# A change to a kernel

A Trainium2 kernel in raw Bass. Each change is traced through the code before it is run; then its result is given, and at the end why.

## The inputs

From the reference program:

~~~python
kernel_name = 'mk_seq_postln_d2_jaxref_r8_2f73bf'
~~~

The reference program's inputs, by name, type and shape:

~~~text
L0_attn_x: float32 [4, 1024, 128]
L0_attn_w_qkv: float32 [128, 384]
L0_attn_b_qkv: float32 [384]
L0_attn_w_proj: float32 [128, 128]
L0_attn_b_proj: float32 [128]
L0_ffn_Wr: float32 [128, 8]
L0_ffn_br: float32 [8]
L0_ffn_W1: float32 [8, 128, 512]
L0_ffn_b1: float32 [8, 512]
L0_ffn_W2: float32 [8, 512, 128]
L0_ffn_b2: float32 [8, 128]
L1_attn_Wq: float32 [128, 128]
L1_attn_bq: float32 [128]
L1_attn_Wk: float32 [128, 128]
L1_attn_bk: float32 [128]
L1_attn_Wv: float32 [128, 128]
L1_attn_bv: float32 [128]
L1_attn_Wo: float32 [128, 128]
L1_attn_bo: float32 [128]
L1_ffn_router_w: float32 [32, 128]
L1_ffn_router_bias: float32 [32]
L1_ffn_gate_w: float32 [32, 128, 128]
L1_ffn_up_w: float32 [32, 128, 128]
L1_ffn_down_w: float32 [32, 128, 128]
L1_ffn_sgate_w: float32 [512, 128]
L1_ffn_sup_w: float32 [512, 128]
L1_ffn_sdown_w: float32 [128, 512]
~~~

## The kernel

This version passes the check below. Parts that the changes do not touch are left out, as marked.

~~~python
import numpy as np
from collections import deque, namedtuple
from contextlib import ExitStack
import concourse.bass as bass
from concourse import mybir
fp32 = mybir.dt.float32
bf16 = mybir.dt.bfloat16
i32 = mybir.dt.int32
u32 = mybir.dt.uint32
ALU = mybir.AluOpType
ACT = mybir.ActivationFunctionType
AX = mybir.AxisListType
P = 128
BATCH, SEQ, C = 4, 1024, 128
N = BATCH * SEQ
TILES = N // P
TB = SEQ // P
HALF = 512
# ... lines 19 to 22 left out
CAP = int(np.ceil(1.2 * N / E0))
# ... lines 24 to 30 left out
PLACE_AT, GATE_AT, WIDE = C, C + 1, C + 2
OUT_OF_RANGE = 1.0e6
GH = 4
STEPS = BATCH * HEADS // GH
PROD = 3 * 3 * HD
# ... lines 36 to 41 stand in the diff
    return np.array([start * start ** i for i in range(HEADS)], np.float32)
class Order:
    def __init__(self, engine, sem, base=0):
        self.engine, self.sem, self.base, self.count = engine, sem, base, 0
    def done(self, instruction):
        self.count += 1
        instruction.then_inc(self.sem, 1)
        self.engine.wait_ge(self.sem, self.base + self.count)
class Later:
    def __init__(self, engine, sem, count=0):
        self.engine, self.sem, self.count = engine, sem, count
# ... lines 53 to 83 left out
    def sb(self, name, shape, dt=fp32):
        return self.ctx.enter_context(self.nc.sbuf_tensor(name, shape, dt))
    def sem(self, name):
        taken = self.ctx.enter_context(self.nc.semaphore(name))
        self.sems.append(taken)
        return taken
def tiles(i, n=TB):
    return bass.ds(i * n, n)
def stage_setup(nc, G, I):
    with ExitStack() as ctx:
        M = Mem(nc, ctx)
        filled, shaped = M.sem("filled"), M.sem("shaped")
        G.spent = M.sems
        with nc.Block() as block:
            @block.gpsimd
            def _(pool):
# ... lines 100 to 106 left out
                pool.iota(G.place_of1[:], pattern=[[1, K1], [P * K1, TILES]], base=0, channel_multiplier=K1,
                          allow_small_or_imprecise_dtypes=True).then_inc(filled, 1)
                pool.iota(G.iota_e[:], pattern=[[1, E1]], base=0, channel_multiplier=0,
                          allow_small_or_imprecise_dtypes=True).then_inc(filled, 1)
                pool.iota(G.iota_eb[:], pattern=[[1, E1]], base=0, channel_multiplier=0,
                          allow_small_or_imprecise_dtypes=True).then_inc(filled, 1)
                pool.iota(G.iota_p[:], pattern=[[P, 2]], base=0, channel_multiplier=1,
                          allow_small_or_imprecise_dtypes=True).then_inc(filled, 1)
                pool.iota(G.lane_b[:], pattern=[[1, P]], base=0, channel_multiplier=0,
# ... lines 116 to 119 left out
                pool.affine_select(out=G.ident[:], in_=G.ident[:], compare_op=ALU.not_equal, fill=1.0,
                                   base=0, pattern=[[-1, P]], channel_multiplier=1).then_inc(shaped, 1)
                pool.affine_select(out=G.before_b[:], in_=G.before_b[:], compare_op=ALU.is_gt, fill=0.0,
                                   base=0, pattern=[[1, P]], channel_multiplier=-1).then_inc(shaped, 1)
                pool.wait_ge(shaped, 2)
def emit_clear(engine, dst, value, cleared):
    rows, width = dst.shape
    each = rows // P
    return engine.dma_start(dst.rearrange("(p s) c -> p s c", s=each),
                            value[:, None, :].to_broadcast([P, each, width])).then_inc(cleared, 16)
# ... lines 130 to 143 left out
    last = None
    for t in range(TB):
        last = dve.tensor_scalar(out_tile(t), y(t), mv[:, t, 0:1], rstd[:, t:t + 1],
                                 ALU.subtract, ALU.mult)
# ... lines 148 to 151 left out
def stage_linear_attention(nc, G, I):
# ... lines 153 to 156 left out
    with ExitStack() as ctx:
        M = Mem(nc, ctx)
# ... lines 159 to 197 left out
        with nc.Block() as block:
            @block.sync
            def _(sp):
                sp.dma_start(xT[:], I["xT"][:, 0:SEQ]).then_inc(xT_here, 16)
                sp.dma_start(w_qkv[:], I["w_qkv"]).then_inc(weights, 16)
                sp.dma_start(bq[:], I["b_q_col"]).then_inc(weights, 16)
                sp.dma_start(bkv[:], I["b_kv"].to_broadcast([P, KV])).then_inc(weights, 16)
                sp.dma_start(head_mask[:], I["c_head_mask"]).then_inc(more_weights, 16)
                sp.dma_start(w_proj[:], I["w_proj"]).then_inc(more_weights, 16)
                sp.dma_start(bproj[:], I["b_proj"].to_broadcast([P, C])).then_inc(more_weights, 16)
                sp.dma_start(w_r[:], I["Wr"]).then_inc(more_weights, 16)
                sp.dma_start(b_r[:], I["br"].to_broadcast([P, E0])).then_inc(more_weights, 16)
                for b in range(BATCH):
                    sp.dma_start(G.x_rows[:, b * TB:(b + 1) * TB, :],
                                 I["x"][b * SEQ:(b + 1) * SEQ, :].rearrange("(t p) c -> p t c", p=P)).then_inc(x_here, 16)
                def load_xT(i):
                    sp.wait_ge(kv_done, i * 4)
                    sp.dma_start(xT[:], I["xT"][:, bass.ds(i * SEQ, SEQ)]).then_inc(xT_here, 16)
# ... lines 216 to 343 left out
            def _(pool):
# ... lines 345 to 347 left out
                for i in range(BATCH):
                    pool.tensor_tensor(G.x_rows[:, tiles(i), :], G.x_rows[:, tiles(i), :],
                                       bproj[:, None, :].to_broadcast([P, TB, C]), ALU.add).then_inc(xb_done, 1)
# ... lines 351 to 357 left out
            def _(dve):
# ... lines 359 to 364 left out
                def front(i):
# ... lines 366 to 369 left out
                    for b in range(4):
                        dve.wait_ge(kv_done, i * 4 + b + 1)
                        dve.tensor_tensor(kv[:, 2 * b:2 * b + 2, 0:KV],
                                          B[6 + b % 2][:].rearrange("p (t n) -> p t n", t=2),
                                          bkv[:, None, :].to_broadcast([P, 2, KV]), ALU.add).then_inc(kv_taken, 1)
# ... lines 375 to 389 left out
                def last(i):
                    dve.wait_ge(logits_psum, i + 1)
                    dve.tensor_tensor(G.logits0[:, tiles(i), :],
                                      B[7][:, 0:TB * E0].rearrange("p (t e) -> p t e", e=E0),
                                      b_r[:, None, :].to_broadcast([P, TB, E0]), ALU.add).then_inc(logits_done, 1)
# ... lines 395 to 455 left out
        self.row = M.sb(name + "_row", [P, TILES])
# ... lines 457 to 475 left out
        last = dve.tensor_tensor(R.onehot[:, k], R.G.iota_eb[:, None, 0:R.E].to_broadcast([P, TILES, R.E]),
                                 R.across(R.top_at_f[:, :, k]), ALU.is_equal)
# ... lines 478 to 497 left out
        last = dve.tensor_copy(R.by_expert[:, :, c * per:c * per + w],
                               total_bank[c][:, 0:w * R.E].rearrange("p (t e) -> p e t", e=R.E))
# ... lines 500 to 505 left out
        last = dve.tensor_tensor(R.position[:, c * per:c * per + w, :],
                                 before_bank[c][:, 0:w * R.E].rearrange("p (t e) -> p t e", e=R.E),
                                 R.by_expert[:, :, c * per:c * per + w].rearrange("p e t -> p t e"), ALU.add)
# ... lines 509 to 512 left out
def stage_route0(nc, G, I):
    BITS = 30
    with ExitStack() as ctx:
        M = Mem(nc, ctx)
# ... lines 517 to 530 left out
        row = M.sb("row_of", [P, K0, TILES])
# ... lines 532 to 542 left out
        with nc.Block() as block:
            @block.sync
            def _(sp):
                sp.dma_start(same_expert[:], I["c_same_expert"]).then_inc(loaded, 16)
                sp.dma_start(first_of[:], I["c_first_of"]).then_inc(loaded, 16)
                sp.dma_start(R.goes_on[:].rearrange("p e t -> p (e t)"),
                             I["c_goes_on"][:, 0:E0 * TILES].to_broadcast([P, E0 * TILES])).then_inc(loaded, 16)
# ... lines 550 to 582 left out
            def _(dve):
# ... lines 584 to 638 left out
                for k in range(K0):
# ... lines 640 to 644 left out
                    for half in range(HALVES):
                        t = slice(half * each, (half + 1) * each)
                        dve.tensor_tensor(in_lane[:, k, t, :], G.lane_b[:, None, :].to_broadcast([P, each, P]),
                                          lane[:, k, t, None].to_broadcast([P, each, P]), ALU.is_equal).then_inc(lanes_done, 1)
# ... lines 649 to 655 left out
def stage_experts0(nc, G, I, S):
    HC = H0 // P
    ST = SLOTS0 // P
    FIRST = min(SLOTS0, HALF)
    PARTS = ((0, FIRST), (FIRST, SLOTS0))
    RING = 3
    with ExitStack() as ctx:
        M = Mem(nc, ctx)
# ... lines 664 to 668 left out
        rows = [M.sb(f"rows_{v}", [P, ST, C]) for v in ring]
# ... lines 670 to 677 left out
        with nc.Block() as block:
# ... lines 679 to 689 left out
            def _(sp):
# ... lines 691 to 693 left out
                for e in range(E0):
# ... lines 695 to 702 left out
                    sp.dma_start(b2[u][:], I["b2"][e:e + 1, :].to_broadcast([P, C])).then_inc(w_here[u], 16)
# ... lines 704 to 713 left out
            def _(pe):
# ... lines 715 to 723 left out
                for e in range(E0):
# ... lines 725 to 727 left out
                    for c in range(HC):
# ... lines 729 to 733 left out
                        for n, (a, b) in enumerate(PARTS):
# ... lines 735 to 741 left out
                    for s in range(ST):
                        n, at = divmod(s * C, HALF)
                        for c in range(HC):
                            if s == 0:
                                pe.wait_ge(h_done, e * HC + c + 1)
                            mm = pe.matmul(B[6 + n][:, at:at + C], hT[:, c, s * P:(s + 1) * P], w2[u][:, c, :],
                                           start=(c == 0 and at == 0), stop=(c == HC - 1), skip_group_check=True)
                    mm.then_inc(y_psum, 1)
            @block.scalar
            def _(act):
                def copy(e):
                    act.wait_ge(xT_psum, e + 1)
                    for n, (a, b) in enumerate(PARTS):
# ... lines 755 to 757 left out
                for e in range(E0):
# ... lines 759 to 762 left out
                    for c in range(HC):
                        act.wait_ge(h_psum, e * HC + c + 1)
                        for n, (a, b) in enumerate(PARTS):
# ... lines 766 to 771 left out
            def _(dve):
                for e in range(E0):
# ... lines 774 to 778 left out
                    for n, (a, b) in enumerate(PARTS):
                        k = (b - a) // P
                        last = dve.tensor_tensor(y[u][:, a // P:b // P, :], B[6 + n][:, 0:b - a].rearrange("p (s c) -> p s c", c=C),
                                                 b2[u][:, None, :].to_broadcast([P, k, C]), ALU.add)
                    last.then_inc(y_done, 1)
LOAD_PARTS = 4
def emit_combine_load(sp, b, got, here, expert_out, choices):
    rows, part = SEQ * choices, SEQ * choices // LOAD_PARTS
    for q in range(LOAD_PARTS):
        t = slice(q * TB // LOAD_PARTS, (q + 1) * TB // LOAD_PARTS)
        sp.dma_start(got[:, t].rearrange("p t k c -> p t (k c)"),
                     expert_out[bass.ds(b * rows + q * part, part), :]
                     .rearrange("(t p k) c -> p t (k c)", p=P, k=choices)).then_inc(here, 16)
def emit_product(engine, b, got, gate, k):
    return engine.tensor_tensor(got[:, :, k, :], got[:, :, k, :], gate[:, tiles(b), k:k + 1].to_broadcast([P, TB, C]), ALU.mult)
def max_units():
    units = []
    for qt in range(TB):
        for seg in range(qt // 4 + 1):
            width = min(HALF, (qt + 1) * P - seg * HALF)
            heads = max(1, min(GH, HALF // width))
            if qt == 0:
                heads = 2
            units += [(qt, seg, h, heads, width) for h in range(0, GH, heads)]
    return units + ["maxima"]
EXP_UNITS = [(c, j) for c in range(2) for j in range(4 * c + 4)]
# ... lines 805 to 815 stand in the diff
    def next(self, by=1):
        b = self.buf + by
        return Step(self.n + by, b % BUFS, self.used + b // BUFS)
LOADS = 5 * 16
def emit_load_alibi(sp, G, I, s):
    sp.dma_start(G.ka[s.buf][ALIBI_AT:ALIBI_AT + 6].rearrange("r h n -> r (h n)"), I["c_alibi"][s.n]).then_inc(G.here[s.buf], 16)
def emit_load(sp, G, I, s):
# ... lines 823 to 826 left out
    for j in range(3):
        sp.dma_start(G.qa[s.buf][j * HD * 3:(j + 1) * HD * 3].rearrange("r h n -> r (h n)"),
                     q.rearrange("o i (d h) n -> (o d) i (h n)", d=HD)).then_inc(G.here[s.buf], 16)
    sp.dma_start(G.ka[s.buf][0:PROD].rearrange("r h n -> r (h n)"),
                 k.rearrange("o j (d h) n -> (o j d) (h n)", d=HD)[:, None, :].to_broadcast([3 * HD, 3, GH * SEQ])
                 ).then_inc(G.here[s.buf], 16)
DIRECT_LOADS = 18
def loads_until(s):
    return s.used * LOADS + LOADS + ((DIRECT_LOADS - 4) * 16 if s.buf == 0 else 0)
def emit_load_direct(sp, G, Q, which, part):
    heads = Q.parts[which][0:GH * HD, part, :]
    rows = (G.qa, G.ka)[which][0]
    for copy in range(3):
        first = (copy * 3 * HD + part) if which == 0 else (part * 3 * HD + copy)
        sp.dma_start(rows[first:first + 3 * HD - 2:3], heads).then_inc(G.here[0], 16)
def schedule(first, more, more2):
# ... lines 843 to 845 left out
    K = len(EXP_UNITS)
    share = [EVEN + min(HALF, (c + 1) * HALF - j * P) / HALF for c, j in EXP_UNITS[:K - 2]]
    upto = [round(len(work) * sum(share[:k]) / sum(share)) for k in range(K - 1)]
    for k in range(K):
# ... lines 850 to 854 left out
        if k == AT_OUT and not first:
# ... lines 856 to 858 left out
def step_plan():
    def flags(n):
        return n == 0, n + 1 < STEPS, n + 2 < STEPS
    count = lambda n: sum(map(len, schedule(*flags(n))))
    base = [len(MAX_UNITS) + EARLY]
    for n in range(STEPS):
        base.append(base[-1] + count(n))
    return flags, base
def run_steps(engine, body):
    flags, base = step_plan()
    for n in range(STEPS):
        body(Step(n, n % BUFS, n // BUFS), base[n], base[n] % 2, flags(n))
    return base[STEPS]
QUARTERS = 4
BATCH_SLOTS = QUARTERS * SLOTS
# ... lines 874 to 878 left out
FINISH = {0: LATER, 1: LATER, 2: AT_ONCE}
# ... lines 880 to 884 left out
def side_units():
    at = {}
    for b in range(BATCH):
# ... lines 888 to 890 left out
        if b:
            f, base = FINISH[b - 1], b * BATCH_SLOTS
# ... lines 893 to 902 left out
def out_numbers():
    flags, base = step_plan()
# ... lines 905 to 934 left out
        self.start0, self.start, self.row = M.sb("start0", [P, E1]), M.sb("start1", [P, E1]), M.sb("row1", [P, TB])
# ... lines 936 to 955 left out
def emit_chain_weights(sp, S, I):
# ... lines 957 to 959 left out
    for dst, name in ((S.b_v, "bv"), (S.b_o, "bo"), (S.b_r, "br1")):
        sp.dma_start(dst[:], I[name].to_broadcast(list(dst.shape))).then_inc(S.weights, 16)
    sp.dma_start(S.goes_on[:].rearrange("p e t -> p (e t)"),
                 I["c_goes_on1"].to_broadcast([P, E1 * TB])).then_inc(S.weights, 16)
# ... lines 964 to 978 left out
        mm = pe.matmul(bank, (S.w_q if kind == "q" else S.w_k)[:], S.xT[:, c * HALF:(c + 1) * HALF], start=True, stop=True)
# ... lines 980 to 1006 left out
        mm = pe.matmul(bank[:, TB * E1:2 * TB * E1], G.ones_b[:], flat, start=False, stop=True, skip_group_check=True)
# ... lines 1008 to 1059 left out
def emit_bias(pool, S, b):
    S.written(pool, ("turn_x", b, 1))
    pool.tensor_tensor(S.x(b), S.x(b), S.b_o[:, None, :].to_broadcast([P, TB, C]), ALU.add).then_inc(S.biased, 1)
# ... lines 1063 to 1078 left out
        last = dve.bn_stats(S.stats[:, t, :], Q.y(t))
    order.mark(last)
    order.ready()
def emit_combine0(pool, S, Q, b):
# ... lines 1083 to 1087 left out
    before = (b - 2) * 4
    pool.wait_ge(Q.summed, before + 1)
    pool.tensor_tensor(got[:, :, 0, :], got[:, :, 0, :], S.x(b), ALU.add).then_inc(Q.summed, 1)
    pool.wait_ge(Q.summed, before + 3)
# ... lines 1092 to 1098 left out
def emit_places1(pool, S, b, k, landed=None):
    G, u = S.G, k % 2
    source = scatter_source(S, b, k)
    before = b * (K1 // 2) + k // 2
# ... lines 1103 to 1108 left out
    elif before:
        pool.wait_ge(S.scattered[u], before * TB * 16)
# ... lines 1111 to 1122 left out
        last = dve.bn_stats(S.stats[:, t, :], y(t))
# ... lines 1124 to 1130 left out
        last = dve.bn_aggr(S.mv[:, t, :], S.stats[:, t, :])
# ... lines 1132 to 1138 left out
def emit_side_vector(dve, S, Q, unit):
# ... lines 1140 to 1142 left out
    if kind == "v":
        rows = Q.v_rows[b % 2]
# ... lines 1145 to 1155 left out
    elif kind == "logits":
        dve.tensor_tensor(S.logits[:], bank[:, 0:TB * E1].rearrange("p (t e) -> p t e", e=E1),
                          S.b_r[:, None, :].to_broadcast([P, TB, E1]), ALU.add).then_inc(S.side_read, 1)
def soften(dve, S, order, b):
# ... lines 1160 to 1163 left out
    dve.tensor_tensor(S.prob[:], S.logits[:], S.total[:, :, None].to_broadcast([P, TB, E1]), ALU.subtract).then_inc(S.exp_in, 1)
# ... lines 1165 to 1178 left out
        last = dve.max(S.top[:, t, :], S.prob[:, t, :])
# ... lines 1180 to 1184 left out
        last = dve.max_index(S.top_at[:, t, :], S.top[:, t, :], S.prob[:, t, :])
# ... lines 1186 to 1193 left out
        last = dve.tensor_tensor(S.onehot[:, k], S.G.iota_eb[:, None, :].to_broadcast(wide),
                                 S.top_at_f[:, :, k, None].to_broadcast(wide), ALU.is_equal)
# ... lines 1196 to 1200 left out
        last = dve.tensor_tensor(S.mask[:] if k == K1 - 1 else S.member[:], S.onehot[:, 0] if k == 1 else S.member[:],
                                 S.onehot[:, k], ALU.add)
# ... lines 1203 to 1208 left out
def place(dve, S, order, b):
# ... lines 1210 to 1220 left out
    order.mark(dve.tensor_tensor(S.by_expert[:], S.by_expert[:], S.start[:, :, None].to_broadcast([P, E1, TB]), ALU.add))
# ... lines 1222 to 1228 left out
def pick(dve, S, order, b):
# ... lines 1230 to 1239 left out
    order.mark(dve.tensor_tensor(G.gate1[:, tiles(b), :], S.top[:, :, 0:K1],
                                 S.total[:, :, None].to_broadcast([P, TB, K1]), ALU.mult))
    yield
    order.ready()
    for k in range(K1):
# ... lines 1245 to 1247 left out
        order.mark(dve.tensor_reduce(S.row[:], S.picked[:], AX.X, ALU.add))
        yield
        order.ready()
        dve.tensor_copy(G.to_row1[:, tiles(b), k], S.row[:]).then_inc(S.rows_ready, 1)
# ... lines 1252 to 1268 left out
class Qkv:
    def __init__(self, M):
        self.got = M.sb("got", [P, TB, K0, C])
        self.full = [M.sb("q_full", [P, SEQ]), M.sb("k_full", [P, SEQ])]
        self.parts = [M.sb("q_parts", [P, 3, SEQ], bf16), M.sb("k_parts", [P, 3, SEQ], bf16)]
        self.v_rows = [M.sb(f"v_rows{u}", [P, HEADS // GH, TB, GH, HD + 1]) for u in range(2)]
# ... lines 1275 to 1280 left out
        return self.got[:, t, 0, :]
def stage_attention(nc, G, I, S):
    with ExitStack() as ctx:
        M = Mem(nc, ctx)
        Q = Qkv(M)
# ... lines 1286 to 1302 stand in the diff
        Q.small_read = small_read
        SMALL, OUT = (4, 5), 6
        _, base_of = step_plan()
        def emit_max_rows(sp, s):
            sp.wait_ge(split, s.n + 1)
            for r in range(3):
                sp.dma_start(qa[s.buf][MAX_AT + r:MAX_AT + r + 1].rearrange("o h (t q) -> o (h t) q", q=P),
                             max_parts[:, r, :]).then_inc(max_here[s.buf], 16)
        with nc.Block() as block:
            @block.sync
            def _(sp):
                def keep_parts(b):
                    for j in range(3):
                        for s, store in enumerate((G.q_steps, G.k_steps)):
                            sp.wait_ge(Q.part_done[s], b * 3 + j + 1)
                            sp.dma_start(store[b * QUARTERS:(b + 1) * QUARTERS, j], Q.parts[s][:, j, :]).then_inc(Q.parts_kept, 16)
                def keep_alt(b):
# ... lines 1320 to 1324 left out
                    sp.dma_start(G.xT_dram[:, b * SEQ:(b + 1) * SEQ], S.xT[:]).then_inc(S.xT_kept, 16)
                for b in range(BUFS):
                    sp.dma_start(qa[b][ALIBI_AT:ALIBI_AT + 3].rearrange("r h n -> r (h n)"),
                                 I["c_alibi"][0, 3:6, :]).then_inc(ones_here, 16)
                for n in range(2):
                    emit_load_alibi(sp, G, I, Step(n, n, 0))
                for j in range(3):
                    for s in range(2):
                        sp.wait_ge(Q.part_done[s], j + 1)
                        emit_load_direct(sp, G, Q, s, j)
# ... lines 1335 to 1340 stand in the diff
                    b, quarter = divmod(s.n, QUARTERS)
                    if more2:
                        if not first:
                            sp.wait_ge(pv, s.n * SLOTS)
# ... lines 1345 to 1357 left out
            def _(pool):
                def gather(b, t):
                    if b and t == 0:
                        pool.wait_ge(S.scaled[0], b * TB)
                    for k in range(K0):
                        emit_gather0(pool, S, Q, b, t, k)
                for t in range(TB):
# ... lines 1365 to 1379 stand in the diff
                pool.wait_ge(blanked, BUFS)
                pool.wait_ge(S.weights, 11 * 16)
                emit_norm(pool, S, 0, 0)
                for t in range(TB):
                    gather(1, t)
                emit_norm(pool, S, 0, 1)
                def widen(n):
                    S.read_past(pool, ("v", n // QUARTERS, 1))
                    if n >= BUFS:
                        pool.wait_ge(pv, (n - BUFS + 1) * SLOTS)
                    pool.tensor_copy(v_wide[n % BUFS][:, :, :, PAD:PAD + HD + 1],
                                     Q.v_rows[n // QUARTERS % 2][:, n % QUARTERS]).then_inc(Q.widened, 1)
                def finish(b, r, g):
# ... lines 1393 to 1396 left out
                    if 0 <= r - f.scatter < f.paced:
                        if t == 0:
                            emit_places1(pool, S, b, k)
                        pool.wait_ge(exps, 2 * g)
                        emit_scatter1(pool, S, b, k, t)
                widen(0)
                for g in range(STEPS * SLOTS):
                    b, r = divmod(g, BATCH_SLOTS)
                    if r % SLOTS == 0 and g // SLOTS + 1 < STEPS:
                        widen(g // SLOTS + 1)
                    if b and r == BIAS_AT:
                        emit_bias(pool, S, b - 1)
                    if b + 1 < BATCH and r in REST_AT:
                        n = REST_AT.index(r)
                        (emit_rest if n < 2 else emit_last_part)(pool, S, Q, n % 2, b + 1)
                    if b + 2 < BATCH and GATHER_AT <= r < GATHER_AT + TB * K0:
# ... lines 1413 to 1415 left out
                        pool.wait_ge(exps, 2 * g)
# ... lines 1417 to 1420 left out
                        emit_norm(pool, S, 0, b + 2)
                    if b:
                        finish(b - 1, r, g)
                    if b >= 2:
# ... lines 1425 to 1436 stand in the diff
                    kind, ahead, u = what
                    bank = B[SMALL[odd]]
                    if number >= 2:
                        pe.wait_ge(small_read, number - 1)
# ... lines 1441 to 1444 left out
                    elif u == "maxima":
                        pe.wait_ge(small_read, number)
                        pe.wait_ge(neg_done, s.n + ahead + 1)
                        mm = pe.transpose(bank[0:TB * GH, 0:P], neg_max[:], G.ident[:])
                    else:
                        b = (s.buf + ahead) % BUFS
# ... lines 1451 to 1454 left out
                        for h in range(heads):
                            mm = pe.matmul(bank[:, h * width:(h + 1) * width], qa[b][0:ROWS_MAX, h0 + h, qt * P:(qt + 1) * P],
                                           ka[b][0:ROWS_MAX, h0 + h, seg * HALF:seg * HALF + width],
                                           start=(h == 0), stop=True, skip_group_check=True)
                        if seg * HALF + width == (qt + 1) * P:
                            for h in range(heads):
                                mm = pe.matmul(bank[:, (h + 1) * width - P:(h + 1) * width], ident_b[:], mask_q[:],
                                               start=False, stop=True, skip_group_check=True)
                    mm.then_inc(small, 1)
                def emit_scores(s, k, pair):
                    c, j = EXP_UNITS[k]
                    q0 = max(c * HALF, j * P)
                    if k or s.n:
# ... lines 1468 to 1484 stand in the diff
                            pe.wait_ge(out_read, s.n)
                    for h in range(GH):
                        mm = pe.matmul(B[OUT][32 * h:32 * (h + 1), q0 - c * HALF:HALF],
                                       v_wide[s.buf][:, j, h, PAD * (1 - c):PAD * (1 - c) + 32],
                                       probs[k % PRING][:, h, 0:(c + 1) * HALF - q0],
                                       start=(k == 0), stop=(k == SLOTS - 1), skip_group_check=True)
                    mm.then_inc(pv, 1)
                number = 0
                for s, units in ((Step(0, 0, 0), MAX_UNITS), (Step(1, 1, 0), MAX_UNITS[:EARLY])):
# ... lines 1494 to 1499 stand in the diff
                    for k, slot in enumerate(schedule(*flags)):
                        behind = []
                        if slot and slot[-1][2] == "maxima":
                            slot, behind = slot[:-1], slot[-1:]
                        apart = [slot[:len(slot) // 3], slot[len(slot) // 3:2 * len(slot) // 3], slot[2 * len(slot) // 3:]]
                        for part, pair in zip(apart, (0, 1, None)):
                            for what in part:
                                emit_small(base + n, (odd + n) % 2, s, what)
# ... lines 1508 to 1518 stand in the diff
                        if s.n * SLOTS + k in SIDE_AT:
# ... lines 1520 to 1526 stand in the diff
                act.wait_ge(S.weights, 11 * 16)
                act.wait_ge(Q.bias_scaled, 1)
                emit_scale(act, S, 0, 0, Q.y, 0, TB)
                for kind, c in QKV_UNITS:
# ... lines 1531 to 1535 left out
                def emit_out(n):
                    act.wait_ge(pv, (n + 1) * SLOTS)
# ... lines 1538 to 1540 left out
                def beside(g):
# ... lines 1542 to 1546 left out
                    if b + 1 < BATCH and r in PARTS_AT:
                        n = PARTS_AT.index(r)
# ... lines 1549 to 1555 left out
                def body(s, base, odd, flags):
                    for k in range(SLOTS):
                        c, j = EXP_UNITS[k]
                        q0 = max(c * HALF, j * P)
                        w = (c + 1) * HALF - q0
                        if k >= PRING or not flags[0]:
                            act.wait_ge(pv, s.n * SLOTS + k - PRING + 1)
                        for pair in range(2):
                            act.wait_ge(scores, s.n * (2 * SLOTS) + 2 * k + pair + 1)
                            act.activation(probs[k % PRING][:, 2 * pair:2 * pair + 2, 0:w],
# ... lines 1566 to 1572 stand in the diff
            @block.vector
            def _(dve):
                order = Later(dve, S.steps)
                queue = Queue()
                dve.memset(B[OUT], 0.0).then_inc(rows_done, 1)
# ... lines 1578 to 1581 left out
                for b in range(BUFS):
# ... lines 1583 to 1592 left out
                for c in range(2):
                    emit_side_vector(dve, S, Q, ("v", 0, c))
                dve.wait_ge(S.norm_done[0], 1)
                for q in range(TB // 2):
# ... lines 1597 to 1604 stand in the diff
                    bank = B[SMALL[odd]]
                    dve.wait_ge(small, number + 1)
                    if kind == "out":
                        v = bank.rearrange("p (t h c e) -> p t h c e", t=4, h=GH, c=2)
# ... lines 1609 to 1614 left out
                        for c in range(2):
                            last = dve.tensor_tensor(S.att[b % 2][:, 4 * c:4 * c + 4, g].rearrange("p t (h e) -> p t h e", h=GH),
                                                     v[:, :, :, c, 0:HD],
                                                     recip[:, :, :, c, None].to_broadcast([P, 4, GH, HD]), ALU.mult)
                        last.then_inc(small_read, 1)
                    elif u == "maxima":
                        order.done(dve.tensor_copy(max_parts[:, 0, :], bank[0:TB * GH, 0:P]))
                        dve.tensor_tensor(max_rest[:], bank[0:TB * GH, 0:P], max_parts[:, 0, :], ALU.subtract).then_inc(small_read, 1)
# ... lines 1623 to 1625 left out
                    else:
# ... lines 1627 to 1630 left out
                        if u == MAX_UNITS[-2]:
# ... lines 1632 to 1636 left out
                            if t.n:
                                b = (t.buf - 1) % BUFS
                                dve.wait_ge(max_here[b], (t.used + (0 if t.buf else -1)) * 48 + 48)
# ... lines 1640 to 1660 left out
                def body(s, base, odd, flags):
                    n = 0
                    for k, slot in enumerate(schedule(*flags)):
                        g = s.n * SLOTS + k
# ... lines 1665 to 1674 left out
                        for m, what in enumerate(slot):
                            emit_small(base + n, (odd + n) % 2, s, what, small_order)
# ... lines 1677 to 1688 left out
                base = run_steps(dve, body)
                queue.drain()
                emit_small(base, base % 2, Step(STEPS - 1, 0, 0), ("out", 0, 0), small_order)
                dve.wait_ge(small_read, base + 1)
# ... lines 1693 to 1748 left out
def stage_tail(nc, G, I, S, F):
    with ExitStack() as ctx:
        M = Mem(nc, ctx)
# ... lines 1752 to 1764 left out
        def wait_scattered(engine, b, k):
            engine.wait_ge(S.scattered[k % 2], ((LAST - 1) * (K1 // 2) * TB + sum(i // TB % 2 == k % 2 for i in range(paced))) * 16)
            if (b, k, TB - 1) in moves:
                wait_landed(engine, landed, moves.index((b, k, TB - 1)) + 1)
        x_last = lambda t: G.x_rows[:, LAST * TB + t, :]
        with nc.Block() as block:
            @block.sync
            def _(sp):
# ... lines 1773 to 1775 left out
                sp.dma_start(F.xT_all[:], G.xT_dram[:, 0:LAST * SEQ]).then_inc(F.xT_here, 16)
# ... lines 1777 to 1784 left out
                for e in range(0, E1, 8):
                    _, rows = nc.values_load_multi_w_load_instructions(
                        end_row[0:1, e:e + 8], engines=(mybir.EngineType.SP,), min_val=0, max_val=E1 * REGION - P,
                        skip_runtime_bounds_check_because="a region holds one row for each token and a tile more")
                    for row in rows:
                        sp.dma_start(G.sorted1[bass.ds(row, P), :], G.blank[:]).then_inc(ends_cleared, 16)
# ... lines 1791 to 1883 left out
def stage_experts1(nc, G, I, F):
    FT, RING = 4, 4
    GROUPS = TILES1 // FT
    with ExitStack() as ctx:
        M = Mem(nc, ctx)
        two = range(2)
        w_gu, w_d = G.w_gu, G.w_down
        rows = [M.sb(f"g_rows{v}", [P, FT, WIDE]) for v in range(RING)]
# ... lines 1892 to 1913 left out
        with nc.Block() as block:
            @block.sync
            def _(sp):
                def load(n, v):
# ... lines 1918 to 1925 left out
                    for t in range(FT):
                        sp.dma_start(rows[v][:, t, :], G.sorted1[bass.ds(at[t] * P, P), :]).then_inc(here[v], 16)
                rolled(sp, load, RING, 0)
            @block.tensor
            def _(pe):
# ... lines 1931 to 1944 left out
                def emit_gu(n, u, es):
# ... lines 1946 to 1948 left out
                    for s in range(FT):
                        at = (s % 2) * 2 * H1
                        mm = pe.matmul(B[2 + 2 * u + s // 2][:, at:at + 2 * H1], xT[u][:, s * P:(s + 1) * P],
                                       w_gu[:, bass.ds(es[s] * (2 * H1), 2 * H1)], start=(s % 2 == 0), stop=True,
                                       skip_group_check=True)
# ... lines 1954 to 2020 left out
            def _(dve):
# ... lines 2022 to 2026 left out
                def emit_y(n, v):
# ... lines 2028 to 2032 left out
                    dve.tensor_tensor(y[v][:], B[7].rearrange("p (s c) -> p s c", c=C),
                                      gate[:, bass.ds(n * FT, FT), None].to_broadcast([P, FT, C]), ALU.mult).then_inc(y_done, 1)
                def take_place(n, v):
                    dve.wait_ge(here[v], uses(n, v, FT * 16) + FT * 16)
                    dve.tensor_copy(place[:, bass.ds(n * FT, FT)], rows[v][:, :, PLACE_AT]).then_inc(place_done, 1)
                    dve.tensor_copy(gate[:, bass.ds(n * FT, FT)], rows[v][:, :, GATE_AT]).then_inc(gate_done, 1)
# ... lines 2039 to 2068 left out
def stage_combine1(nc, G, I, F, out):
    HALF_TILES = TB // 2
    HALVES = 2 * BATCH
    with ExitStack() as ctx:
        M = Mem(nc, ctx)
# ... lines 2074 to 2084 left out
        with nc.Block() as block:
# ... lines 2086 to 2137 left out
            def _(sp):
                rows = HALF * K1 // 2
                for i in range(HALVES):
                    for q in range(2):
                        t = slice(rows_of(i).start + q * 2, rows_of(i).start + q * 2 + 2)
                        sp.dma_start(got[i // 2][:, t].rearrange("p t k c -> p t (k c)"),
                                     G.expert_out1[(2 * i + q) * rows:(2 * i + q + 1) * rows, :]
# ... lines 2145 to 2154 left out
def build(nc, I, out):
    G = Shared()
    with ExitStack() as ctx:
        M = Mem(nc, ctx)
# ... lines 2159 to 2171 left out
        G.q_steps = nc.dram_tensor("q_steps", [STEPS, 3, GH * HD, SEQ], bf16, kind="Internal").ap()
        G.k_steps = nc.dram_tensor("k_steps", [STEPS, 3, GH * HD, SEQ], bf16, kind="Internal").ap()
# ... lines 2174 to 2199 left out
def alibi_rows():
    bfloat = mybir.dt.np(bf16)
    dist = (SEQ - 1 - np.arange(SEQ)).astype(np.float32)
    value = -slopes()[:, None] * dist[None, :]
    parts = []
    for _ in range(3):
        parts.append(value.astype(bfloat))
        value = value - parts[-1].astype(np.float32)
# ... lines 2208 to 2213 stand in the diff
    head = np.arange(C) // HD
    gdh = np.arange(C).reshape(HEADS // GH, GH, HD).transpose(0, 2, 1).ravel()
    return {
        "x": x, "xT": x.T, "w_qkv": f["L0_attn_w_qkv"], "b_q_col": f["L0_attn_b_qkv"][:C, None],
        "b_kv": f["L0_attn_b_qkv"][None, C:], "w_proj": f["L0_attn_w_proj"], "b_proj": f["L0_attn_b_proj"][None],
        "Wr": f["L0_ffn_Wr"], "br": f["L0_ffn_br"][None],
        "W1": f["L0_ffn_W1"], "W2": f["L0_ffn_W2"].reshape(E0, H0 // P, P, C).transpose(0, 2, 1, 3),
# ... lines 2221 to 2227 stand in the diff
        "sd": f["L1_ffn_sdown_w"].T.reshape(HS // P, P, C).transpose(1, 0, 2),
        "gu": np.stack([f["L1_ffn_gate_w"], f["L1_ffn_up_w"]], 1).transpose(3, 0, 1, 2).reshape(C, E1 * 2 * H1),
        "down": f["L1_ffn_down_w"].transpose(2, 0, 1).reshape(H1, E1 * C),
        "c_same_expert": (np.arange(P)[:, None] % E0 == np.arange(P)[None, :] % E0).astype(np.float32),
        "c_first_of": (np.arange(P)[:, None] == np.arange(E0)[None, :]).astype(np.float32),
        "c_goes_on": (np.arange(E0 * TILES) % TILES > 0).astype(np.float32)[None],
        "c_goes_on1": (np.arange(E1 * TB) % TB > 0).astype(np.float32)[None],
        "c_head_mask": np.concatenate([head[:, None] == head[None, :], head[:, None] == np.arange(HEADS)[None, :]],
                                      1).astype(np.float32),
    }
def kernel(**inputs):
# ... lines 2239 to 2241 left out
    arrays = {f"in_{k}": np.ascontiguousarray(v) for k, v in layouts(inputs).items()}
    I = {k[3:]: nc.dram_tensor(k, a.shape, mybir.dt.from_np(a.dtype), kind="ExternalInput").ap()
         for k, a in arrays.items()}
    out = nc.dram_tensor("out_x", (BATCH, SEQ, C), fp32, kind="ExternalOutput").ap()
# ... lines 2246 to 2248 left out
~~~

## The check

Each version is built for the chip and then run in the instruction-level simulator with its race detector on. The run must end, and the outputs must be finite and agree with the reference within bounds. A version can fail by a data race, a semaphore race, a deadlock, NaN or inf, wrong values, a read of memory that it has not written, or a refusal by the build. The simulator fills memory that was never written with NaN and refuses most reads of bytes that still belong to an earlier tile.

## Change 1, to the kernel above

~~~diff
--- before.py
+++ after.py
@@ -36,6 +36,9 @@
 ALIBI_AT, MAX_AT = PROD, PROD + 3
 ROWS_MAX, ROWS_ALL = PROD + 3, PROD + 6
 MASKED = -1.0e30
+GROUP = 21
+GROUP_ROWS = -(-SEQ // GROUP) - 1
+ROWS_SCORES = ROWS_ALL + GROUP_ROWS
 SCORE_SCALE = float(1 / np.sqrt(np.float32(HD)))
 def slopes():
     start = 2.0 ** (-2.0 ** (-(np.log2(HEADS) - 3)))
@@ -805,11 +808,15 @@
 MAX_UNITS = max_units()
 SLOTS = len(EXP_UNITS)
 EARLY = 8
-AT_OUT = 2
+AT_OUT = 3
 PAD, WIDTH = 16, 48
 BUFS = 3
 EVEN = 1.0
 PRING = 3
+def on_diagonal(k):
+    c, j = EXP_UNITS[k]
+    return j >= 4 * c
+MASKED_SLOTS = [k for k in range(SLOTS) if on_diagonal(k)]
 class Step:
     def __init__(self, n, buf, used):
         self.n, self.buf, self.used = n, buf, used
@@ -1286,17 +1293,17 @@
         qa = G.qa = [M.sb(f"qa{b}", [P, GH, SEQ], bf16) for b in range(BUFS)]
         ka = G.ka = [M.sb(f"ka{b}", [P, GH, SEQ], bf16) for b in range(BUFS)]
         here = G.here = [M.sem(f"operands_here{b}") for b in range(BUFS)]
-        ones_here = M.sem("ones_here")
+        ones_here, groups_here = M.sem("ones_here"), M.sem("groups_here")
         probs = [M.sb(f"probs{b}", [P, GH, HALF]) for b in range(PRING)]
         outT = [M.sb(f"outT{c}", [P, HALF]) for c in range(2)]
         v_wide = [M.sb(f"v_wide{b}", [P, TB, GH, WIDTH]) for b in range(BUFS)]
         maxima, neg_max = M.sb("maxima", [P, 2, GH, TB]), M.sb("neg_max", [P, TB * GH])
         max_parts, max_rest = M.sb("max_parts", [TB * GH, 3, P], bf16), M.sb("max_rest", [TB * GH, P])
         recips = [M.sb(f"recip{c}", [P, 4, GH, 2]) for c in range(2)]
-        ident_b, mask_q, mask_k = M.sb("ident_b", [P, P], bf16), M.sb("mask_q", [P, P], bf16), M.sb("mask_k", [P, P], bf16)
+        ident_b, mask_q = M.sb("ident_b", [P, P], bf16), M.sb("mask_q", [P, P], bf16)
         max_here = [M.sem(f"max_rows_here{b}") for b in range(BUFS)]
         preset, masks, blanked = M.sem("preset"), M.sem("masks"), M.sem("v_blanked")
-        scores, exps, pv = M.sem("scores"), M.sem("exps"), M.sem("pv")
+        scores, exps, masked, pv = M.sem("scores"), M.sem("exps"), M.sem("masked"), M.sem("pv")
         small, small_read, out_read, split = M.sem("small"), M.sem("small_read"), M.sem("out_read"), M.sem("split")
         order_sem, rows_done, neg_done = M.sem("order"), M.sem("rows_done"), M.sem("neg_done")
         PS, B = G.psum, G.bank
@@ -1335,6 +1342,9 @@
                 keep_parts(0)
                 sp.wait_ge(Q.parts_kept, 96)
                 emit_load(sp, G, I, Step(1, 1, 0))
+                for b in range(BUFS):
+                    for s, rows in enumerate((qa[b], ka[b])):
+                        sp.dma_start(rows[ROWS_ALL:ROWS_SCORES], I["c_groups"][s][:, None, :].to_broadcast([GROUP_ROWS, GH, SEQ])).then_inc(groups_here, 16)
                 emit_max_rows(sp, Step(0, 0, 0))
                 def body(s, base, odd, flags):
                     first, more, more2 = flags
@@ -1365,15 +1375,12 @@
                     gather(0, t)
                 pool.memset(ident_b[:], 0.0).then_inc(preset, 1)
                 pool.memset(mask_q[:], 0.0).then_inc(preset, 1)
-                pool.memset(mask_k[:], 0.0).then_inc(preset, 1)
                 pool.memset(maxima[:], -3.0e38).then_inc(preset, 1)
-                pool.wait_ge(preset, 4)
+                pool.wait_ge(preset, 3)
                 pool.affine_select(out=ident_b[:], in_=ident_b[:], compare_op=ALU.not_equal, fill=1.0,
                                    base=0, pattern=[[-1, P]], channel_multiplier=1).then_inc(masks, 1)
                 pool.affine_select(out=mask_q[:], in_=mask_q[:], compare_op=ALU.is_ge, fill=MASKED,
                                    base=0, pattern=[[-1, P]], channel_multiplier=1).then_inc(masks, 1)
-                pool.affine_select(out=mask_k[:], in_=mask_k[:], compare_op=ALU.is_ge, fill=MASKED,
-                                   base=0, pattern=[[1, P]], channel_multiplier=-1).then_inc(masks, 1)
                 for start in (S.start0, S.start):
                     pool.iota(start[:], pattern=[[REGION, E1]], base=0, channel_multiplier=0,
                               allow_small_or_imprecise_dtypes=True).then_inc(S.start_set, 1)
@@ -1425,12 +1432,17 @@
                         finish(b - 2, r + BATCH_SLOTS, g)
                     if b + 1 == BATCH and r == BIAS_AT + SLOTS:
                         emit_bias(pool, S, b)
+                    if on_diagonal(g % SLOTS):
+                        corner = probs[g % SLOTS % PRING][:, :, 0:P]
+                        pool.wait_ge(exps, 2 * g + 2)
+                        pool.affine_select(out=corner, in_=corner, compare_op=ALU.is_ge, fill=0.0, base=0,
+                                           pattern=[[0, GH], [1, P]], channel_multiplier=-1).then_inc(masked, 1)
             @block.tensor
             def _(pe):
                 pe.wait_ge(S.weights, 11 * 16)
                 for kind, c in QKV_UNITS:
                     emit_side_tensor(pe, S, Q, (kind, 0, c))
-                pe.wait_ge(masks, 3)
+                pe.wait_ge(masks, 2)
                 pe.wait_ge(ones_here, BUFS * 16)
                 pe.wait_ge(rows_done, 1)
                 def emit_small(number, odd, s, what):
@@ -1468,17 +1480,17 @@
                         pe.wait_ge(exps, s.n * (2 * SLOTS) + 2 * k + pair - 1)
                     for h in (2 * pair, 2 * pair + 1):
                         out = B[h][:, 0:(c + 1) * HALF - q0]
-                        mm = pe.matmul(out, ka[s.buf][0:ROWS_ALL, h, j * P:(j + 1) * P],
-                                       qa[s.buf][0:ROWS_ALL, h, q0:(c + 1) * HALF], start=True, stop=True,
+                        mm = pe.matmul(out, ka[s.buf][0:ROWS_SCORES, h, j * P:(j + 1) * P],
+                                       qa[s.buf][0:ROWS_SCORES, h, q0:(c + 1) * HALF], start=True, stop=True,
                                        skip_group_check=True)
-                        if q0 == j * P:
-                            mm = pe.matmul(out[:, 0:P], ident_b[:], mask_k[:], start=False, stop=True,
-                                           skip_group_check=True)
                     mm.then_inc(scores, 1)
                 def emit_pv(s, k):
                     c, j = EXP_UNITS[k]
                     q0 = max(c * HALF, j * P)
-                    pe.wait_ge(exps, s.n * (2 * SLOTS) + 2 * k + 2)
+                    if on_diagonal(k):
+                        pe.wait_ge(masked, s.n * len(MASKED_SLOTS) + MASKED_SLOTS.index(k) + 1)
+                    else:
+                        pe.wait_ge(exps, s.n * (2 * SLOTS) + 2 * k + 2)
                     if k == 0:
                         pe.wait_ge(Q.widened, s.n + 1)
                         if s.n:
@@ -1494,6 +1506,7 @@
                     for u in units:
                         emit_small(number, number % 2, s, ("max", 0, u))
                         number += 1
+                pe.wait_ge(groups_here, 2 * BUFS * 16)
                 def body(s, base, odd, flags):
                     pe.wait_ge(max_here[s.buf], s.used * 48 + 48)
                     n = 0
@@ -1508,11 +1521,11 @@
                                 n += 1
                             if pair is not None:
                                 emit_scores(s, k, pair)
-                        if k:
-                            emit_pv(s, k - 1)
+                        if k >= 2:
+                            emit_pv(s, k - 2)
                         elif not flags[0]:
                             before = Step(s.n - 1, (s.buf - 1) % BUFS, 0)
-                            emit_pv(before, SLOTS - 1)
+                            emit_pv(before, SLOTS - 2 + k)
                         for what in behind:
                             emit_small(base + n, (odd + n) % 2, s, what)
                             n += 1
@@ -1520,7 +1533,8 @@
                             emit_side_tensor(pe, S, Q, SIDE_AT[s.n * SLOTS + k])
                 base = run_steps(pe, body)
                 last = Step(STEPS - 1, (STEPS - 1) % BUFS, 0)
-                emit_pv(last, SLOTS - 1)
+                for k in (SLOTS - 2, SLOTS - 1):
+                    emit_pv(last, k)
                 emit_small(base, base % 2, last, ("out", 0, 0))
             @block.scalar
             def _(act):
@@ -1566,7 +1580,7 @@
                                            PS[:, 2 * pair:2 * pair + 2, 0:w], ACT.Exp).then_inc(exps, 1)
                             if pair == 0:
                                 beside(s.n * SLOTS + k)
-                        if k == 0 and not flags[0]:
+                        if k == 1 and not flags[0]:
                             emit_out(s.n - 1)
                 run_steps(act, body)
                 emit_out(STEPS - 1)
@@ -1597,8 +1611,8 @@
                     combine_pair(dve, S, Q, order, 1, q)
                 queue.add(aggregate(dve, S, order, 0, 1))
                 queue.drain()
-                dve.wait_ge(masks, 3)
-                dve.wait_ge(preset, 4)
+                dve.wait_ge(masks, 2)
+                dve.wait_ge(preset, 3)
                 dve.wait_ge(S.start_set, 2)
                 def emit_small(number, odd, s, what, order):
                     kind, ahead, u = what
@@ -2208,6 +2222,9 @@
     rows = np.stack(parts, 1).reshape(HEADS // GH, GH, 3, SEQ).transpose(0, 2, 1, 3).reshape(HEADS // GH, 3, GH * SEQ)
     rows = np.concatenate([rows, np.ones_like(rows)], 1)
     return np.tile(rows, (BATCH, 1, 1))
+def group_rows():
+    group, row = np.arange(SEQ) // GROUP, np.arange(GROUP_ROWS)[:, None]
+    return np.stack([group == row, np.where(group > row, MASKED, 0.0)]).astype(mybir.dt.np(bf16))
 def layouts(a):
     f = {k: np.asarray(v) for k, v in a.items()}
     x = f["L0_attn_x"].reshape(N, C)
@@ -2221,7 +2238,7 @@
         "b1": f["L0_ffn_b1"].reshape(E0, H0 // P, P).transpose(0, 2, 1), "b2": f["L0_ffn_b2"],
         "Wq": f["L1_attn_Wq"][:, gdh], "Wk": f["L1_attn_Wk"][:, gdh], "Wv": f["L1_attn_Wv"],
         "bq": f["L1_attn_bq"][gdh, None], "bk": f["L1_attn_bk"][gdh, None], "bv": f["L1_attn_bv"][None],
-        "c_alibi": alibi_rows(),
+        "c_alibi": alibi_rows(), "c_groups": group_rows(),
         "Wo": f["L1_attn_Wo"], "bo": f["L1_attn_bo"][None],
         "Wr1": f["L1_ffn_router_w"].T, "br1": f["L1_ffn_router_bias"][None],
         "sg": f["L1_ffn_sgate_w"].T, "su": f["L1_ffn_sup_w"].T,
~~~

### Trace

1. Hunks in order.
 - Constants: `GROUP`, `GROUP_ROWS`, `ROWS_SCORES`.
 - `AT_OUT` goes from 2 to 3; `on_diagonal` and `MASKED_SLOTS` are new.
 - Semaphores `groups_here` and `masked` appear; tensor `mask_k` goes.
 - SP: six DMAs into rows `ROWS_ALL:ROWS_SCORES` of each `qa[b]`, `ka[b]`.
 - Pool: one memset and one `affine_select` fewer; `preset` wait 4 to 3; per diagonal slot, an in-place `affine_select` on `probs`.
 - PE: `masks` 2; scores contract over more rows without the mask matmul; `emit_pv` waits on `masked` and lags two slots; a `groups_here` wait; two PV calls at the end.
 - ACT: `emit_out` after k==1. DVE: `masks` 2, `preset` 3.
 - Host: `group_rows` and `c_groups`.

2. Shapes. `store[b * QUARTERS:(b + 1) * QUARTERS, j]` takes 128 partitions over 4 quarters of GH*HD, so HD = 8. PROD = 72, ALIBI_AT = 72, MAX_AT = 75, ROWS_ALL = 78. ceil(1024/21) = 49, so GROUP_ROWS = 48 and ROWS_SCORES = 126. That fits 128 partitions, starting at 0, a legal contraction. SBUF shrinks by `mask_k`.

3. Who writes rows 78 to 125? `rows[ROWS_ALL:ROWS_SCORES]` is [48, 4, 1024] bf16; the source `I["c_groups"][s][:, None, :]` broadcast is [48, 4, 1024]. `group_rows` stacks two [48, 1024] arrays cast to bf16, so no cast is asked of an SP DMA. Six DMAs give 6*16 = 96, and `pe.wait_ge(groups_here, 2 * BUFS * 16)` is 96, the full count, before `run_steps`. The Trainium skill's DMA page says only the full count means landed; this is it. Could later loads overwrite them? `emit_load` writes 0:72, the ALiBi load 72:78, the max rows 75:78. They remain constant.

4. Could SP stall before those DMAs? They follow `emit_load(... Step(1, 1, 0))` and precede `emit_max_rows(sp, Step(0, 0, 0))`, which waits `split`. PE's early maxima read only `0:ROWS_MAX`, 75 rows, ahead of the `groups_here` wait. No cycle there, and the partitions are disjoint from those being read.

5. Does the mask mean the same? The stationary operand is `ka` (keys on output partitions), the moving one `qa`. `qa` holds group == row, `ka` holds MASKED where group > row. Key k and query q give -1e30 exactly when group(k) > group(q), for group(q) up to 47; group 48 is the last, with nothing after it. Only one product is nonzero, so no overflow. What remains is k > q in one group of 21, at most 20 apart. Its exponent is not bounded by the causal maximum: the ALiBi slope is at most 2^-0.5, adding at most about 14, plus a product difference. exp reaches inf only above about 88, which would need a large product difference between near keys; bounded by ordinary inputs. The corner select then replaces these.

6. Corner. For a diagonal slot, q0 = j*P, so columns 0:P are queries jP to jP+127, partitions keys jP to jP+127. `pattern=[[0, GH], [1, P]]` with `channel_multiplier=-1` keeps q - k >= 0 and fills 0. Later columns have q past every key. For j < 4c all keys precede queries. The select is on fp32 SBUF, legal for Pool, and each core rewrites its own partitions.

7. Counts. SLOTS = 4 + 8 = 12. MASKED_SLOTS = [0,1,2,3,8,9,10,11], 8 per step. Pool increments once per diagonal g. First: slot 0 gives 1, `emit_pv` waits 0+0+1 = 1. Middle: n=5, k=9 waits 40+5+1 = 46; Pool has done 40 plus slots 0-3, 8, 9 = 46. Last: n=15, k=11 waits 128, the total. STEPS = 16. The ring index `g % SLOTS % PRING` equals `k % PRING`.

8. Races on `probs`. Pool waits `exps` 2g+2, both pairs of slot g written. PE reads after `masked`; non-diagonal slots keep the `exps` wait. ACT writes slot g+3 after pv >= g+1, that is, PV of slot g is done, hence the select before it. Closed by `act.wait_ge(pv, s.n * SLOTS + k - PRING + 1)`.

9. Does a lag of two with a ring of three lock up? Slot 3 of step 0: ACT needs pv 1, and PE issues PV 0 at its slot 2, before scores 3. In general PE at slot g needs exps through g-1; ACT at g-1 needs PV g-4, issued at PE slot g-2. PV g-2 needs Pool's select on g-2, needing exps 2g-2. No cycle among these three. Boundary: PE slots 0 and 1 give PV 10 and 11 of the previous step (`SLOTS - 2 + k`), the tail gives 10 and 11 of step 15; total 192. `B[OUT]`: PV 0 comes at slot 2 after `out_read`; ACT's `emit_out` follows its slot 1 exps and needs pv n*12, issued in PE slot 1. PE slot 2 scores pair 1 needs only exps of slot 1, already counted.

10. `AT_OUT` = 3: the out unit follows `emit_out`, moved alike from 0 to 1. PE and DVE both iterate `schedule`, so numbers and parity agree. The maxima units number 39 plus "maxima"; with EARLY 8 the maxima fall near 80 percent of the work, well past slot 3, so `behind` is not disturbed. The side plan (`SIDE_AT`, `FINISH`) is left out; whether a side unit expects the output at slot 2 cannot be seen.

11. Operand buffers. SP's `pv` wait of s.n*SLOTS now meets PE slot 1 instead of 0. It refills buffer (s-1)%3 for step s+2, whose early maxima come late in step s. `widen(n)` at g = (n-1)*12 waits pv (n-2)*12, whose selects Pool issued a whole step earlier.

12. New danger: PE now depends on Pool every diagonal slot. A Pool wait in iteration g on PE work later than about slot g+1 would form a cycle. The visible ones are `exps` 2*g (satisfied by slot g-1), the select's `exps` 2*g+2 (satisfied by slot g) and `widen`. `emit_bias`, `finish` and `emit_rest` wait on side work whose slots are in omitted lines; the paced `pool.wait_ge(exps, 2 * g)` shows the plan already follows g. Not settled, but no visible wait reaches ahead.

13. Removed pieces. `mask_k` took one `preset` and one `masks`; the three visible waits on each side became 3 and 2: Pool 3, DVE 3 and 2, PE 2. `ident_b` and `mask_q` are still used for the maxima. The last PE write per scores group is now the one matmul with `start=True`, so each bank's bits clear first; `mm.then_inc(scores, 1)` sits on the second head's matmul, and the skill's TensorE page says matmuls complete in program order.

14. Weighing. No visible fault. The riskiest new access is Pool's in-place write of `probs`, closed by `masked` towards PE and `pv` towards ACT. The residual risk is a cycle through unseen side waits, made possible by the Pool dependence and the `AT_OUT` shift. The forecast is a pass, with deadlock as the leading alternative.

Verdict before the run: it passes the check (chance of passing: 78 in 100).

### Result

The version passed the check. It also gave the right result on a Trainium2 chip.

## Why change 1 passed

A near version produced NaN or inf:

~~~text
NonfiniteError: dt.float32@psum_set:[[4096, 128], [1, 1024]]_acted has 8 nonfinite elements, 0.006103515625%
~~~

From that version to this one (the hunks that bear on the fault; 3 others are left out):

~~~diff
--- before.py
+++ after.py
@@ -37,4 +37,7 @@
 ROWS_MAX, ROWS_ALL = PROD + 3, PROD + 6
 MASKED = -1.0e30
+GROUP = 21
+GROUP_ROWS = -(-SEQ // GROUP) - 1
+ROWS_SCORES = ROWS_ALL + GROUP_ROWS
 SCORE_SCALE = float(1 / np.sqrt(np.float32(HD)))
 def slopes():
@@ -1340,4 +1343,7 @@
                 sp.wait_ge(Q.parts_kept, 96)
                 emit_load(sp, G, I, Step(1, 1, 0))
+                for b in range(BUFS):
+                    for s, rows in enumerate((qa[b], ka[b])):
+                        sp.dma_start(rows[ROWS_ALL:ROWS_SCORES], I["c_groups"][s][:, None, :].to_broadcast([GROUP_ROWS, GH, SEQ])).then_inc(groups_here, 16)
                 emit_max_rows(sp, Step(0, 0, 0))
                 def body(s, base, odd, flags):
@@ -1475,6 +1481,6 @@
                     for h in (2 * pair, 2 * pair + 1):
                         out = B[h][:, 0:(c + 1) * HALF - q0]
-                        mm = pe.matmul(out, ka[s.buf][0:ROWS_ALL, h, j * P:(j + 1) * P],
-                                       qa[s.buf][0:ROWS_ALL, h, q0:(c + 1) * HALF], start=True, stop=True,
+                        mm = pe.matmul(out, ka[s.buf][0:ROWS_SCORES, h, j * P:(j + 1) * P],
+                                       qa[s.buf][0:ROWS_SCORES, h, q0:(c + 1) * HALF], start=True, stop=True,
                                        skip_group_check=True)
                     mm.then_inc(scores, 1)
@@ -2216,4 +2223,7 @@
     rows = np.concatenate([rows, np.ones_like(rows)], 1)
     return np.tile(rows, (BATCH, 1, 1))
+def group_rows():
+    group, row = np.arange(SEQ) // GROUP, np.arange(GROUP_ROWS)[:, None]
+    return np.stack([group == row, np.where(group > row, MASKED, 0.0)]).astype(mybir.dt.np(bf16))
 def layouts(a):
     f = {k: np.asarray(v) for k, v in a.items()}
~~~

The place most easily broken is the Exp that now runs before the causal mask. The PE mask matmul is gone, and Pool's `affine_select` zeroes the triangle only after `act.activation(..., ACT.Exp)` has written `probs`. The max rows subtract a maximum over causal keys, so a future key has no bound of its own. `alibi_rows` gives key k the term -slope * (1023 - k): a key d places ahead gains slope * d, with a steepest slope of 2^-0.5, about 0.707.

The near version has the late select but no group rows. In a diagonal 128 x 128 block d reaches 127, worth about 89.8, above the fp32 exp limit near 88.7. Its message, 8 nonfinite elements in an `_acted` PSUM view, fits: 8 of 128 * 1024 is the printed 0.0061%. The simulator objects at the activation, before the select can discard the values. Which elements overflowed is not printed; the far corner for the steepest head is likely.

Here `np.where(group > row, MASKED, 0.0)` against `group == row`, contracted through `ROWS_SCORES`, adds -1e30 to every key in a later group. Only keys at most 20 ahead in the same group of 21 survive, worth about 14.1, and the select removes those. The rule comes from the code's arithmetic and the message.

The trace in hindsight. Step 5 decided it: it found that the unmasked exponent lies within a group, at most 20 apart, and set about 14 against 88. It did not compute the 127-apart case, about 89.8, that the group rows prevent.

Step 13 is false: "the three visible waits on each side". Each semaphore has two visible waits: `preset` on Pool and DVE, `masks` on PE and DVE.

Step 5's "bounded by ordinary inputs" is a guess about the data; the pass settles it for the checked inputs only. Step 10 (`SIDE_AT`, `FINISH`, the position of the maxima) and step 12 (side waits) rest on left-out lines; the pass shows no deadlock in the simulator, and the chip run gave the right result.

To carry over. When a causal mask moves from before Exp to after it, bound the exponent of the keys still unmasked at Exp, ALiBi gain included, because a later select does not stop the overflow from being reported.
